# A change to a kernel

A Trainium2 kernel in Tile for eight cores. Each change is traced through the code before it is run; then its result is given, and at the end why.

## The inputs

From the reference program:

~~~python
kernel_name = 'mk_sandwich_d1_jaxref_r8_ef7f6a'
~~~

The reference program's inputs, by name, type and shape, before any split over the cores:

~~~text
L0_attn_hidden_states: bfloat16 [2, 2048, 256]
L0_attn_Wqkv: bfloat16 [4096, 256]
L0_attn_bqkv: bfloat16 [4096]
L0_attn_Wz: bfloat16 [2048, 256]
L0_attn_bz: bfloat16 [2048]
L0_attn_Wb: bfloat16 [16, 256]
L0_attn_bb: bfloat16 [16]
L0_attn_Wa: bfloat16 [16, 256]
L0_attn_ba: bfloat16 [16]
L0_attn_conv_w: bfloat16 [4096, 4]
L0_attn_conv_b: bfloat16 [4096]
L0_attn_dt_bias: bfloat16 [16]
L0_attn_A_log: bfloat16 [16]
L0_attn_norm_w: bfloat16 [128]
L0_attn_Wout: bfloat16 [256, 2048]
L0_attn_bout: bfloat16 [256]
L0_ffn_sw1: bfloat16 [128, 256]
L0_ffn_swg: bfloat16 [128, 256]
L0_ffn_sw2: bfloat16 [256, 128]
L0_ffn_rw1: bfloat16 [16, 128, 64]
L0_ffn_rwg: bfloat16 [16, 128, 64]
L0_ffn_rw2: bfloat16 [16, 64, 128]
L0_ffn_Wg: bfloat16 [16, 256]
L0_ffn_Wdown: bfloat16 [64, 256]
L0_ffn_Wup: bfloat16 [256, 64]
L0_ffn_biases: bfloat16 [16]
~~~

## The kernel

This version passes the check below. Parts that the changes do not touch are left out, as marked.

~~~python
import numpy as np
import concourse.bass as bass
from concourse import mybir
DT = mybir.dt
F32, F16, BF16 = DT.float32, DT.float16, DT.bfloat16
AF = mybir.ActivationFunctionType
ALU = mybir.AluOpType
AX = mybir.AxisListType
GROUPS = [list(range(8))]
NC = 16
G4 = ("core_b", "hbm")
def input_shard_spec():
    return {
        "L0_attn_Wz": (G4, None),
        "L0_attn_bz": (G4,),
        "L0_attn_Wb": (G4, None),
        "L0_attn_bb": (G4,),
        "L0_attn_Wa": (G4, None),
        "L0_attn_ba": (G4,),
        "L0_attn_dt_bias": (G4,),
        "L0_attn_A_log": (G4,),
        "L0_attn_Wout": (None, G4),
    }
def _table():
    p = np.arange(128)[:, None]
    f = np.arange(128)[None, :]
    ident = (p == f).astype(np.float32)
    mneg = np.where(f < p, -30000.0, 0.0).astype(np.float32)
    f32 = np.arange(32)[None, :]
    nst = np.where(f32 > p % 32, -1.0, 0.0).astype(np.float32)
    i32 = (f32 == p % 32).astype(np.float32)
    sel = np.zeros((128, 8, 128), np.float32)
    for q in range(8):
        sel[2 * q, q, :64] = 1.0
        sel[2 * q + 1, q, 64:] = 1.0
    r = p % 32
    hd = p // 32
    one = r * 0 + 1
    cols = [
        -1.0 * np.isin(r, (1, 2, 4, 5, 17, 18)),
        -1.0 * np.isin(r, (2, 5, 18)),
        -1.0 * (r < 3) + np.isin(r, (16, 17, 18)),
        1.0 * np.isin(r, (3, 4, 5)),
        1.0 * (r < 16),
        1.0 - 2.0 * (p < 4),
    ]
    cols += [1.0 * np.isin(r, (3, 4, 5)) * (hd == h) for h in range(4)]
    cols += [1.0 * np.isin(r, (0, 1, 2, 16, 17, 18)) * (hd == h) for h in range(4)]
    cols = [c.astype(np.float32) for c in cols]
    ex = np.zeros((128, 128), np.float32)
    for h in range(4):
        ex[h, 32 * h:32 * h + 16] = 1.0
        ex[4 + h, 32 * h + 16:32 * h + 32] = -1.0
    return np.ascontiguousarray(
        np.concatenate([ident] + cols + [nst, i32, ex, mneg, sel.reshape(128, 1024)], axis=1)
    )
def kernel(tc, ins, outs):
    nc = tc.nc
    A = {k[len("L0_attn_"):]: v for k, v in ins.items() if k.startswith("L0_attn_")}
    Fi = {k[len("L0_ffn_"):]: v for k, v in ins.items() if k.startswith("L0_ffn_")}
    out = outs[0]
    V, S, PE, P, SY = nc.vector, nc.scalar, nc.tensor, nc.gpsimd, nc.sync
    pid = nc.partition_id()
    g = pid % 4
    brow = (pid // 4) * 2048
    tbl = _table()
    table = nc.inline_tensor(tbl, name="ctable")
    ab = np.zeros((2, 128, 2, 128), np.float32)
    for b in range(2):
        ab[b, :, b, :] = np.eye(128)
    abt = nc.inline_tensor(ab.reshape(256, 256), name="abtable")
    from contextlib import ExitStack
    es = ExitStack()
    with es:
        cp = es.enter_context(tc.sbuf_pool(name="const", bufs=1))
        ps = es.enter_context(tc.psum_pool(name="ps", bufs=1))
        def ptile0(tag, shape, dtype=F32):
            bufs = 1
            return ps.tile(shape, dtype, name="ps" + tag, tag=tag, bufs=bufs)
        ptile = ptile0
        rot = [0]
        def rtile(shape, dtype=F32):
            rot[0] += 1
            return ptile0("CDFO"[rot[0] % 4], shape, dtype)
        cnt = [0]
        def evac(o, i):
            cnt[0] += 1
            if cnt[0] % 2:
                V.tensor_copy(o, i)
            else:
                S.activation(o, i, AF.Copy)
        B4 = [128, 4, 128]
        id16 = cp.tile([128, 128], F16, name="id16")
        idb = cp.tile([128, 128], BF16, name="idb")
        mneg = cp.tile(B4, F16, name="mneg")
        nst = cp.tile([128, 32], F16, name="nst")
        i32 = cp.tile([128, 32], F16, name="i32")
        ones_b = cp.tile([128, 128], BF16, name="ones_b")
        ones_h = cp.tile([128, 128], F16, name="ones_h")
        sel16 = cp.tile([16, 8, 128], F16, name="sel16")
        epst = cp.tile([128, 4], F32, name="epst")
        mhalf = cp.tile([128, 4], F32, name="mhalf")
        V.memset(epst[:, 0:1], 1e-5)
        V.memset(epst[:, 1:2], 1e-6)
        V.memset(epst[:, 2:3], 1.0)
        V.memset(mhalf[:], -0.5)
        V.memset(ones_b[:], 1.0)
        V.memset(ones_h[:], 1.0)
        bp = es.enter_context(tc.sbuf_pool(name="big", bufs=1))
        qk = bp.tile([128, 4, 2048], F16, name="qk")
        Kt = bp.tile([128, NC, 2, 128], F16, name="Kt")
        hT = bp.tile([128, 2, 4 + 2048], F16, name="hT")
        WTv = bp.tile([128, 2, 4, 512], F16, name="WTv")
        WzT = bp.tile([128, 2, 512], F16, name="WzT")
        gcol = bp.tile([128, NC, 4], F32, name="gcol")
        ecol = bp.tile([128, NC, 4], F16, name="ecol")
        gend = bp.tile([128, 4, NC], F32, name="gend")
        WoT = bp.tile([128, 4, 256], F16, name="WoT")
        nqe = bp.tile([128, NC, 2], F32, name="nqe")
        rw1T = bp.tile([128, 8, 128], BF16, name="rw1T")
        rwgT = bp.tile([128, 8, 128], BF16, name="rwgT")
        rw2T = bp.tile([128, 8, 128], BF16, name="rw2T")
        sw1T = bp.tile([128, 2, 128], BF16, name="sw1T")
        swgT = bp.tile([128, 2, 128], BF16, name="swgT")
        sw2T = bp.tile([128, 256], BF16, name="sw2T")
        WgT = bp.tile([128, 2, 16], BF16, name="WgT")
        WdT = bp.tile([128, 2, 128], BF16, name="WdT")
        WupT = bp.tile([128, 256], BF16, name="WupT")
        idAB = bp.tile([128, 2, 128], F16, name="idAB")
        xo = bp.tile([128, 4, 256], BF16, name="xo")
        boutr = bp.tile([1, 256], BF16, name="boutr")
        bias_b = bp.tile([128, 16], BF16, name="bias_b")
        with tc.sbuf_pool(name="p1", bufs=1, side="right") as p1, tc.sbuf_pool(name="p1w", bufs=2, side="right") as pw2:
            WTq = p1.tile([128, 2, 4, 512], F16, name="WTq")
            scol = p1.tile([128, 1], F32, name="scol")
            WabT = p1.tile([128, 2, 128], F16, name="WabT")
            idt = p1.tile([128, 334], F32, name="idt")
            idf = idt[:, 0:128]
            mcol = [idt[:, 128 + i:129 + i] for i in range(14)]
            set6 = S.preload_act_table_set("natural_log_exp_and_others")
            with tc.sbuf_pool(name="p0", bufs=1) as p0, tc.sbuf_pool(name="p0w", bufs=3) as pw:
                xb = p0.tile([128, NC, 256], BF16, name="xb")
                xflat = A["hidden_states"][:, :, :].rearrange("b s d -> (b s) d")
                for i in range(4):
                    if i == 1:
                        SY.dma_start(out=idt[:], in_=table[:, 0:334])
                    SY.dma_start(
                        out=xb[:, 4 * i:4 * i + 4, :],
                        in_=xflat[bass.ds(brow + 512 * i, 512), :].rearrange("(c p) d -> p c d", p=128),
                    )
                W8 = p0.tile([8, 256], BF16, name="W8")
                c8 = p0.tile([8, 3], BF16, name="c8")
                Wn = p0.tile([128, 12, 256], BF16, name="Wn")
                cw = p0.tile([128, 8, 4], BF16, name="cw")
                cb = p0.tile([128, 8], BF16, name="cb")
                bq = p0.tile([128, 12], BF16, name="bq")
# ... lines 157 to 162 left out
                for (o, n, base, mul) in ((0, 2, 0, 256), (2, 2, 1024, 256), (4, 4, 2048, 512)):
                    rows = bass.ds(g * mul + base, n * 128)
                    SY.dma_start(out=Wn[:, o:o + n, :], in_=A["Wqkv"][rows, :].rearrange("(c p) d -> p c d", p=128))
                    P.dma_start(out=cw[:, o:o + n, :], in_=A["conv_w"][rows, :].rearrange("(c p) d -> p c d", p=128))
                    P.dma_start(out=cb[:, o:o + n], in_=A["conv_b"][rows].rearrange("(c p) -> p c", p=128))
                    P.dma_start(out=bq[:, o:o + n], in_=A["bqkv"][rows].rearrange("(c p) -> p c", p=128))
                P.dma_start(out=bq[:, 8:12], in_=A["bz"][:].rearrange("(c p) -> p c", p=128))
                SY.dma_start(out=Wn[:, 8:12, :], in_=A["Wz"][:, :].rearrange("(c p) d -> p c d", p=128))
                tab = p0.tile([128, 128], F32, name="tab")
                tabs = p0.tile([16, 1024], F32, name="tabs")
                SY.dma_start(out=tab[:], in_=table[:, 334:462])
                SY.dma_start(out=tabs[:], in_=table[0:16, 462:1486])
                Wo = p0.tile([128, 2, 512], BF16, name="Wo")
                SY.dma_start(out=Wo[:], in_=A["Wout"][:, :].rearrange("(c p) d -> p c d", p=128))
                nw = p0.tile([128, 1], BF16, name="nw")
                SY.dma_start(out=nw[:], in_=A["norm_w"][:].unsqueeze(1))
                f1 = p0.tile([128, 16, 64], BF16, name="f1")
                fg = p0.tile([128, 16, 64], BF16, name="fg")
                f2 = p0.tile([128, 8, 128], BF16, name="f2")
                SY.dma_start(out=f1[:], in_=Fi["rw1"][:, :, :].rearrange("e h l -> h e l"))
                SY.dma_start(out=fg[:], in_=Fi["rwg"][:, :, :].rearrange("e h l -> h e l"))
                SY.dma_start(out=f2[:], in_=Fi["rw2"][:, :, :].rearrange("(q e) l h -> (e l) q h", e=2))
                s1 = p0.tile([128, 256], BF16, name="s1")
                sg = p0.tile([128, 256], BF16, name="sg")
                s2 = p0.tile([128, 2, 128], BF16, name="s2")
                wg = p0.tile([16, 256], BF16, name="wg")
                wd = p0.tile([128, 256], BF16, name="wd")
                wu = p0.tile([128, 2, 2, 64], BF16, name="wu")
                SY.dma_start(out=s1[:], in_=Fi["sw1"][:, :])
                SY.dma_start(out=sg[:], in_=Fi["swg"][:, :])
                SY.dma_start(out=s2[:], in_=Fi["sw2"][:, :].rearrange("(c p) d -> p c d", p=128))
                SY.dma_start(out=wg[:], in_=Fi["Wg"][:, :])
                SY.dma_start(out=wd[0:64, :], in_=Fi["Wdown"][:, :])
                SY.dma_start(out=wd[64:128, :], in_=Fi["Wdown"][:, :])
                for i in range(2):
                    SY.dma_start(out=wu[:, :, i, :], in_=Fi["Wup"][:, :].rearrange("(c p) d -> p c d", p=128))
                SY.dma_start(out=boutr[:], in_=A["bout"][:].unsqueeze(0))
                SY.dma_start(out=bias_b[:], in_=Fi["biases"][:].unsqueeze(0).to_broadcast([128, 16]))
                abf = p0.tile([128, 2, 128], F32, name="abf")
                SY.dma_start(out=abf[:], in_=abt[bass.ds((pid // 4) * 128, 128), :].rearrange("p (a b) -> p a b", a=2))
                SY.dma_start(out=xo[:], in_=xflat[bass.ds(brow + g * 128, 1664), :].rearrange("(r q) d -> q r d", q=128)[:, 0:13:4, :])
                V.tensor_copy(id16[:], idf)
                msel = p1.tile([128, 4], BF16, name="msel")
                V.tensor_copy(msel[:], idt[:, 134:138])
                V.memset(hT[:, :, 0:4], 0.0)
                mv = p0.tile([128, NC, 2], F32, name="mv")
                rs = p0.tile([128, NC], F32, name="rs")
                nb = p0.tile([128, NC], F32, name="nb")
                for i in range(4):
                    for c in range(4 * i, 4 * i + 4):
                        st = pw.tile([128, 6], F32, name="st")
# ... lines 214 to 221 left out
                    for c in range(4 * i, 4 * i + 4):
                        h = pw.tile([128, 256], F16, name="h")
                        if c % 2:
                            S.activation(h[:], xb[:, c, :], AF.Identity, scale=rs[:, c:c + 1], bias=nb[:, c:c + 1])
                        else:
                            V.tensor_scalar(h[:], xb[:, c, :], rs[:, c:c + 1], nb[:, c:c + 1], ALU.mult, ALU.add)
                        for hf in range(2):
# ... lines 229 to 232 left out
                ex16 = p0.tile([8, 128], F16, name="ex16")
                V.tensor_copy(ex16[:], exf)
                r8 = p0.tile([8, 4], F32, name="r8")
                junk8 = p0.tile([8, 256], BF16, name="junk8")
                S.activation(junk8[:], W8[:], AF.Copy, accum_out=r8[:, 0:1])
                V.tensor_tensor(r8[:, 1:2], c8[:, 0:1], c8[:, 1:2], ALU.add)
                V.tensor_tensor(r8[:, 1:2], r8[:, 1:2], r8[:, 0:1], ALU.subtract)
                V.tensor_scalar(r8[:, 1:2], r8[:, 1:2], 1.0 / 256, None, ALU.mult)
                W8t = p0.tile([8, 256], F16, name="W8t")
# ... lines 242 to 244 left out
                pt = ptile("C", [128, 4, 128])
# ... lines 246 to 250 left out
                Lb = p1.tile([128, 2048], BF16, name="Lb")
                Rb = p1.tile([128, 4, 2048], BF16, name="Rb")
                rmask = p1.tile([128, 512], F32, name="rmask")
# ... lines 254 to 256 left out
                rsw = p0.tile([128, 12], F32, name="rsw")
                cbf = p0.tile([128, 8], F32, name="cbf")
                Wt = p0.tile([128, 12, 256], F16, name="Wt")
                def wprep(ct0):
                    cs = slice(ct0, ct0 + 4)
                    for ct in range(ct0, ct0 + 4):
                        junk = pw.tile([128, 256], BF16, name="junk")
                        S.activation(junk[:], Wn[:, ct, :], AF.Copy, accum_out=rsw[:, ct:ct + 1])
                    V.tensor_tensor(rsw[:, cs], bq[:, cs], rsw[:, cs], ALU.subtract)
                    V.tensor_scalar(rsw[:, cs], rsw[:, cs], 1.0 / 256, None, ALU.mult)
                    for ct in range(ct0, ct0 + 4):
# ... lines 268 to 276 left out
                    for ct in range(ct0, ct0 + 4):
                        dg = pw.tile(B4, F16, name="dg")
                        P.tensor_tensor(dg[:], id16[:].unsqueeze(1).to_broadcast(B4), cw[:, ct, :].unsqueeze(2).to_broadcast(B4), ALU.mult)
                        db = pw.tile([128, 128], F16, name="db")
                        V.tensor_scalar(db[:], id16[:], cbf[:, ct:ct + 1], None, ALU.mult)
                        for hf in range(2):
                            pt = rtile(B4)
                            PE.matmul(pt[:], Wt[:, ct, 128 * hf:128 * hf + 128], dg[:], start=True, stop=False, skip_group_check=True)
                            PE.matmul(pt[:, 3, :], ones_h[:], db[:], start=False, stop=True, skip_group_check=True)
                            dst = WTq if ct < 4 else WTv
                            evac(dst[:, hf, :, 128 * (ct % 4):128 * (ct % 4) + 128], pt[:])
                wprep(0)
                gts = []
                for hv in range(4):
                    GA = pw2.tile([128, 512], F32, name="GA", bufs=4)
                    sp = pw2.tile([128, 512], F32, name="sp", bufs=4)
                    t0 = 4 + 512 * hv
                    pg = ptile("DF"[hv % 2], [128, 512])
                    for hf in range(2):
                        PE.matmul(pg[:], WabT[:, hf, :], hT[:, hf, t0:t0 + 512], start=hf == 0, stop=hf == 1)
                    S.activation(sp[:], pg[:], AF.Abs)
                    V.tensor_scalar(GA[:], pg[:], 0.0, None, ALU.max)
                    S.activation(sp[:], sp[:], AF.Exp, scale=-1.0)
                    lastg = S.activation(sp[:], sp[:], AF.Ln, bias=epst[:, 2:3])
                    gts.append((GA, sp))
                def qkproj(tt, ct):
                    rot[0] += 1
                    pq = ptile("B%d" % (rot[0] % 3), [128, 512])
                    n = 0
                    for k in range(4):
                        for hf in range(2):
                            o = 4 + 512 * tt + k - 3
                            PE.matmul(pq[:], WTq[:, hf, k, 128 * ct:128 * ct + 128], hT[:, hf, o:o + 512], start=n == 0, stop=n == 7)
                            n += 1
                    return S.activation(qk[:, ct, 512 * tt:512 * tt + 512], pq[:], AF.Silu)
                def knorm(tt):
                    tsl = slice(512 * tt, 512 * tt + 512)
                    sq = pw2.tile([128, 2, 512], BF16, name="sq")
                    V.tensor_tensor(sq[:], qk[:, 2:4, tsl], qk[:, 2:4, tsl], ALU.mult)
                    pn = ptile("A", [128, 4, 2])
                    for c in range(4):
                        for kh in range(2):
                            PE.matmul(pn[:, c, kh:kh + 1], sq[:, kh, 128 * c:128 * c + 128], ones_b[:, 0:1], start=True, stop=True)
                    nk = pw2.tile([128, 4, 2], F32, name="nk")
                    V.tensor_scalar(nk[:], pn[:], 1e-6, None, ALU.add)
                    rk = pw2.tile([128, 4, 2], F16, name="rk")
                    P.tensor_tensor(rk[:], nk[:], mhalf[:, 0:1].unsqueeze(2).to_broadcast([128, 4, 2]), ALU.pow)
                    return rk
                def kscale(tt, rk):
                    tsl = slice(512 * tt, 512 * tt + 512)
                    for kh in range(2):
                        pn = ptile("A", [128, 512])
                        for c in range(4):
                            PE.matmul(pn[:, 128 * c:128 * c + 128], rk[:, c, kh:kh + 1].to_broadcast([128, 128]), id16[:], start=True, stop=True)
                        V.tensor_tensor(qk[:, 2 + kh, tsl], qk[:, 2 + kh, tsl], pn[:], ALU.mult)
                def ktr(tt):
                    for c in range(4 * tt, 4 * tt + 4, 2):
                        pt = ptile("A", B4, F16)
                        for i in range(4):
                            PE.transpose(pt[:, i, :], qk[:, 2 + i % 2, 128 * (c + i // 2):128 * (c + i // 2) + 128], id16[:])
                        S.activation(Kt[:, c:c + 2, :, :].rearrange("p a b d -> p (a b) d"), pt[:], AF.Copy)
                def qnorm(tt):
                    tsl = slice(512 * tt, 512 * tt + 512)
                    sq = pw2.tile([128, 2, 512], BF16, name="sq")
                    S.activation(sq[:], qk[:, 0:2, tsl], AF.Square)
                    pn = ptile("A", [128, 4, 2])
                    for c in range(4):
                        for kh in range(2):
                            PE.matmul(pn[:, c, kh:kh + 1], sq[:, kh, 128 * c:128 * c + 128], ones_b[:, 0:1], start=True, stop=True)
                    V.tensor_scalar(nqe[:, 4 * tt:4 * tt + 4, :], pn[:], 1e-6, 16 * 1.28e-4, ALU.add, ALU.mult)
                with tc.issue_after(lastg.ins):
                    rks = []
                    for tt in range(5):
                        qkproj(tt % 4, 2 if tt < 4 else 0)
                        mid = qkproj(tt % 4, 3 if tt < 4 else 1)
                        if tt < 4:
                            rks.append(knorm(tt))
                        if tt:
                            with tc.issue_after(mid.ins):
                                kscale(tt - 1, rks[tt - 1])
                    for tt in range(1, 4):
# ... lines 358 to 365 left out
                pce = ptile("A", [128, 2, 64])
                pc = pce[:, 0, :].rearrange("p (a b) -> p a b", b=4)
                pe = pce[:, 1, :].rearrange("p (a b) -> p a b", a=4)
                for hv in range(4):
# ... lines 370 to 374 left out
                    Sr = pw2.tile([128, 512], BF16, name="Sr")
                    tb = pw2.tile([128, 512], BF16, name="tb")
# ... lines 377 to 382 left out
                    for h in range(4):
                        (V if h < 3 else P).tensor_scalar(Rb[:, h, hsl], Sr[:], mcol[6 + h], mcol[10 + h], ALU.mult, ALU.add)
                    for c in range(4):
                        PE.matmul(pc[:, 4 * hv + c, :], Sr[:, 128 * c:128 * c + 128], msel[:], start=True, stop=True)
# ... lines 387 to 394 left out
                nwf = p0.tile([128, 1], F32, name="nwf")
# ... lines 396 to 401 left out
                def tr_group(dst, srcs, kk=128):
                    pt = rtile([128, 4, 128], BF16)
                    for i, s in enumerate(srcs):
                        PE.transpose(pt[0:kk, i, 0:s.shape[0]], s, idb[0:s.shape[0], 0:s.shape[0]])
                    return pt
                for src, dst in ((f1, rw1T), (fg, rwgT)):
                    for q in range(2):
                        pt = tr_group(None, [src[:, 2 * j:2 * j + 2, :].rearrange("p a b -> p (a b)") for j in range(4 * q, 4 * q + 4)])
# ... lines 410 to 425 left out
            PA = p3.tile([128, NC, 4, 2, 128], F16, name="PA")
            part2 = p3.tile([128, 4, 8, 256], F16, name="part2")
            XTs = [p3.tile([128, 8, 128], F16, name="XT%d" % i) for i in range(4)]
            N1s = [p3.tile([64, 8, 64], F16, name="N1%d" % i) for i in range(3)]
# ... lines 430 to 433 left out
            Vts, Zts, Xs, Wns, Dls, tqs = {}, {}, {}, {}, {}, {}
            done = set()
            def inv(p):
                c0 = 2 * p
# ... lines 438 to 440 left out
                XT, N1 = XTs[p % 4], N1s[p % 3]
                ip = p3w if p % 3 < 2 else w2
                BT = ip.tile(X8, F16, name="BT" + iv)
                for i in range(4):
                    r = slice(32 * i, 32 * i + 32)
                    P.tensor_tensor(
                        BT[r, :, :].rearrange("p (a b) s -> p a b s", a=2), PA[r, c0:c0 + 2, :, 1, r],
                        nst[r, :].unsqueeze(1).unsqueeze(1).to_broadcast([32, 2, 4, 32]), ALU.mult)
                YX = ip.tile([128, 2, 8, 32], F16, name="YX" + iv)
                P.tensor_tensor(YX[:, 1, :, :], BT[:], i32[:].unsqueeze(1).to_broadcast(X8), ALU.add)
                Bk = ip.tile(X8, F16, name="Bk" + iv)
# ... lines 452 to 459 left out
                Bk = ip.tile(X8, F16, name="Bk" + iv)
                V.transpose(Bk[:].rearrange("p a b -> p (a b)"), YX[:, 0, :, :].rearrange("p a b -> p (a b)"))
                yield
                for rnd in range(3):
# ... lines 464 to 468 left out
                    YX2 = ip.tile([128, 2, 8, 32], F16, name="YX" + iv)
                    S.activation(YX2[:, 0, :, :], pb[:, 0, :, :], AF.Copy)
                    Bk = ip.tile(X8, F16, name="Bk" + iv)
                    V.transpose(Bk[:].rearrange("p a b -> p (a b)"), YX2[:, 0, :, :].rearrange("p a b -> p (a b)"))
                    V.tensor_tensor(YX2[:, 1, :, :], pb[:, 1, :, :], YX[:, 1, :, :], ALU.add)
                    YX = YX2
# ... lines 475 to 480 left out
                X5 = ip.tile(X8, F16, name="X5" + iv)
                V.tensor_tensor(X5[:], pb[:], YX[:, 1, :, :], ALU.add)
                T3 = ip.tile(X8, F16, name="T3" + iv)
# ... lines 484 to 492 left out
                for e, (c, h) in enumerate(e8):
                    for b in (0, 64):
                        PE.matmul(pm[b + 32:b + 64, e, :], PA[b:b + 32, c, h, 1, b + 32:b + 64], T3[b:b + 32, e, :], start=True, stop=True, tile_position=(b, b + 32))
                Mt = ip.tile(X8, F16, name="Mt" + iv)
                for b in (32, 96):
# ... lines 498 to 509 left out
                for e, (c, h) in enumerate(e8):
                    PE.matmul(pl[64:128, e, :], PA[0:64, c, h, 1, 64:128], N1[:, e, :], start=True, stop=True, tile_position=(0, 64))
                M2 = ip.tile([128, 8, 64], F16, name="M2" + iv, bufs=1)
                S.activation(M2[64:128, :, :], pl[64:128, :, :], AF.Copy)
# ... lines 514 to 518 left out
                for j in range(2):
                    c = c0 + j
                    Kb = Kt[:, c, :, :].unsqueeze(2).to_broadcast([128, 2, 2, 128])
                    Kg = p3w.tile([128, 2, 2, 128], F16, name="Kg")
# ... lines 523 to 526 left out
                    Wns[c] = p3w.tile(B4, F16, name="Wneg", bufs=5)
                    S.activation(Wns[c][:], pw_[:], AF.Copy, scale=-1.0)
                    Xs[c] = XT[:, 4 * j:4 * j + 4, :]
                    done.add(("inv", c))
                    yield
            def invs(p0_):
                while p0_ == 2 and "w2" not in done:
                    yield
                for p in range(p0_, 8, 3):
                    while p >= 4 and ("st", 2 * (p - 4) + 1) not in done:
                        yield
                    yield from inv(p)
            early = [invs(0), invs(1), invs(2)]
            with tc.issue_after(lasts.ins):
                lds = S.preload_act_table_set("natural_log_exp_and_others")
            with tc.issue_after(lds.ins):
                S.activation(gcol[:], pc, AF.Exp)
                S.activation(gend[:], pe, AF.Exp)
                for tt in range(4):
                    for c in range(4 * tt, 4 * tt + 4):
# ... lines 547 to 550 left out
                        pd = ptile("DF"[c % 2], B4)
                        PE.matmul(pd[:].rearrange("p a b -> p (a b)"), id16[:], mneg[:].rearrange("p a b -> p (a b)"), start=True, stop=False, skip_group_check=True)
                        PE.matmul(pd[:], Lb[:, ts_], Rb[:, :, ts_], start=False, stop=True, skip_group_check=True)
                        E = pw2.tile(B4, F16, name="E", bufs=3)
                        laste = S.activation(E[:], pd[:], AF.Exp)
                        V.tensor_copy(ecol[:, c, :], E[:, :, 127])
                        gs = pw2.tile([128, 2, 2, 128], F16, name="gs")
                        S.activation(gs[:], gr[:], AF.Copy)
                        for kh in range(2):
                            V.tensor_tensor(
                                PA[:, c, 2 * kh:2 * kh + 2, :, :],
                                gs[:, kh, :, :].unsqueeze(1).to_broadcast([128, 2, 2, 128]),
                                E[:, 2 * kh:2 * kh + 2, :].unsqueeze(2).to_broadcast([128, 2, 2, 128]),
                                ALU.mult,
                            )
                        for e in range(2):
                            if c >= 2 + 2 * e:
                                next(early[e])
        done.add("w2")
        w2 = es.enter_context(tc.sbuf_pool(name="w2", bufs=2, side="right", reuse_waits="tile"))
        w3 = es.enter_context(tc.sbuf_pool(name="w3", bufs=5, side="right", reuse_waits="tile"))
        fp = es.enter_context(tc.sbuf_pool(name="ffn", bufs=1, side="right", reuse_waits="tile"))
        fw = es.enter_context(tc.sbuf_pool(name="ffw", bufs=2, side="right", reuse_waits="tile"))
        def proj():
            for c in range(NC):
                while c >= 5 and ("out", c - 5) not in done:
                    yield
                with tc.issue_after(laste.ins):
                    pv = ptile("A", [128, 512])
# ... lines 580 to 585 left out
                    Vts[c] = w3.tile([128, 512], F16, name="Vt")
                    S.activation(Vts[c][:], pv[:], AF.Silu)
                    yield
                    pz = ptile("A", [128, 512])
                    for hf in range(2):
                        PE.matmul(pz[:], hT[:, hf, 4 + 128 * c:132 + 128 * c], WzT[:, hf, :], start=hf == 0, stop=hf == 1)
                    Zts[c] = w3.tile([128, 512], F16, name="Zt")
                    S.activation(Zts[c][:], pz[:], AF.Silu)
                done.add(("proj", c))
                yield
        def states():
            state = None
            for c in range(NC):
                while ("inv", c) not in done or ("proj", c) not in done:
                    yield
                while c >= 2 and ("o", c - 2) not in done:
                    yield
                ts_ = slice(128 * c, 128 * c + 128)
                X, Wn_ = Xs[c], Wns[c]
                Kb = Kt[:, c, :, :].unsqueeze(2).to_broadcast([128, 2, 2, 128])
                Kd = w2.tile([128, 2, 2, 128], F16, name="Kd")
                P.tensor_tensor(Kd[:], Kb, ecol[:, c, :].rearrange("p (a b) -> p a b", a=2).unsqueeze(3).to_broadcast([128, 2, 2, 128]), ALU.mult)
                pdl = ptile("C", B4)
                for h in range(4):
                    PE.matmul(pdl[:, h, :], X[:, h, :], Vts[c][:, 128 * h:128 * h + 128], start=h == 0, stop=state is None, skip_group_check=True)
                if state is not None:
                    for h in range(4):
                        PE.matmul(pdl[:, h, :], Wn_[:, h, :], state[:, h, :], start=False, stop=True, skip_group_check=True)
                Dl = w2.tile(B4, F16, name="Dl")
                S.activation(Dl[:], pdl[:], AF.Copy)
                tq = None
                if state is not None:
                    pqs = ptile("O", B4)
                    for kh in range(2):
                        PE.matmul(pqs[:, 2 * kh:2 * kh + 2, :], qk[:, kh, ts_], state[:, 2 * kh:2 * kh + 2, :], start=True, stop=True)
                    tq = w2.tile(B4, F16, name="tq")
                    for h in range(4):
                        S.activation(tq[:, h, :], pqs[:, h, :], AF.Copy, scale=gcol[:, c, h:h + 1])
                Dls[c], tqs[c] = Dl, tq
                yield
                if c < NC - 1:
                    pS = ptile("C", B4)
                    for h in range(4):
                        PE.matmul(pS[:, h, :], Kd[:, h // 2, h % 2, :], Dl[:, h, :], start=True, stop=True)
                    Sn = w2.tile(B4, F16, name="Sn")
                    if state is None:
                        V.tensor_copy(Sn[:], pS[:])
                    else:
                        for h in range(4):
                            V.scalar_tensor_tensor(Sn[:, h, :], state[:, h, :], gend[:, h, c:c + 1], pS[:, h, :], ALU.mult, ALU.add)
                    state = Sn
                done.add(("st", c))
                yield
        sss = {}
        def outs_():
            for c in range(NC):
                while ("st", c) not in done:
                    yield
                po = ptile("D", B4)
                if tqs[c] is not None:
                    PE.matmul(po[:], id16[:], tqs[c][:], start=True, stop=False, skip_group_check=True)
                for h in range(4):
                    PE.matmul(po[:, h, :], PA[:, c, h, 0, :], Dls[c][:, h, :], start=tqs[c] is None and h == 0, stop=True, skip_group_check=True)
                done.add(("o", c))
                ss = w2.tile([128, 4], F32, name="ss", bufs=3)
                o2 = w2.tile(B4, F16, name="o2", bufs=1)
                for h in range(4):
                    S.activation(o2[:, h, :], po[:, h, :], AF.Square, accum_out=ss[:, h:h + 1])
                V.scalar_tensor_tensor(
                    ss[:].rearrange("p (a b) -> p a b", a=2), ss[:].rearrange("p (a b) -> p a b", a=2), 16.0 / 128,
                    nqe[:, c, :].unsqueeze(2).to_broadcast([128, 2, 2]), ALU.mult, ALU.add)
                P.tensor_tensor(ss[:], ss[:], mhalf[:], ALU.pow)
                sss[c] = ss
                og = w2.tile(B4, F16, name="og")
                V.tensor_tensor(og[:], po[:], Zts[c][:].rearrange("p (h d) -> p h d", h=4), ALU.mult)
                dg = w2.tile(B4, F16, name="dg")
                V.tensor_tensor(dg[:], id16[:].unsqueeze(1).to_broadcast(B4), ss[:].unsqueeze(2).to_broadcast(B4), ALU.mult)
                yield
                pt = ptile("O", B4)
                for h in range(4):
                    PE.matmul(pt[:, h, :], og[:, h, :], dg[:, h, :], start=True, stop=True)
                oT = w2.tile(B4, F16, name="oT")
                S.activation(oT[:], pt[:], AF.Copy)
                yield
                pp = ptile("O", [128, 256])
                for h in range(4):
                    PE.matmul(pp[:], oT[:, h, :], WoT[:, h, :], start=h == 0, stop=h == 3)
                S.activation(part2[:, c // 4, c % 4::4, :], pp[:].unsqueeze(1).to_broadcast([128, 2, 256]), AF.Copy)
                done.add(("out", c))
                yield
        y3 = fp.tile([128, 3, 256], BF16, name="y3")
        def stats(src):
            st = fw.tile([128, 6], F32, name="stf")
            V.bn_stats(st[:], src)
            mvt = fw.tile([128, 2], F32, name="mvt")
            V.bn_aggr(mvt[:], st[:])
            r = fw.tile([128, 1], F32, name="rst")
            P.tensor_scalar(r[:], mvt[:, 1:2], 1e-5, None, ALU.add)
            P.tensor_tensor(r[:], r[:], mhalf[:, 0:1], ALU.pow)
            return mvt[:, 0:1], r[:]
        def ffn(rnd):
            last = rnd == 3
            tags = (
                dict(pa="F", pt="F", pr="F", pxl="F", pg="FF", pf="FF", py="FF", psh="F", pacc="F", pout="F"),
                dict(pa="F", pt="B0", pr="B1", pxl="B2", pg=("F", "F"), pf=("B0", "B1"), py=("B2", "B2"), psh="B0", pacc="B1", pout="F"),
                dict(pa="A", pt="D", pr="O", pxl="C", pg="CC", pf="DO", py=("A", "B0"), psh="B1", pacc="B2", pout="A"),
            )[max(rnd - 1, 0)]
            def ptile(key, shape, dtype=F32, i=0):
                t = tags[key]
                return ptile0(t if t in ("B0", "B1", "B2") else t[i % len(t)], shape, dtype)
            rc = fp.tile([128, 8, 256], F16, name="rc", bufs=2)
            P.tensor_copy(rc[:, 0, 0:1], sss[4 * rnd + 3][:, 0:1])
            with tc.collective(replica_groups=GROUPS, shared_outs=[rc[:]], sems=1) as cc:
                (recv,) = cc.sems
                inc = cc.remote_dma_broadcast_einops(
                    rc[:], part2[:, rnd, :, :], remote_sem=recv, rearrange="R p S f -> S p R f")
                cc.wait_inc(recv, inc, acquire=[rc[:]])
            done.add(("a2a", rnd))
            yield
            pa = ptile("pa", [128, 256])
            for s_ in range(8):
                PE.matmul(pa[:], idAB[:, s_ // 4, :], rc[:, s_, :], start=s_ == 0, stop=False)
            PE.matmul(pa[:], ones_b[0:1, :], boutr[:], start=False, stop=True)
            m, r = stats(pa[:])
            if last:
                ev3 = PA[:, 0:6, :, :, :].rearrange("p a b c d -> p (a b c d)").bitcast(BF16).rearrange("p (r f) -> p r f", r=8)
                gather(ev3, y3[:].rearrange("p a d -> p (a d)"), r)
                for b in range(2):
                    for k in range(3):
                        SY.dma_start(
                            out=out[b, 512 * k:512 * k + 512, :].rearrange("(r p) d -> p r d", p=128),
                            in_=ev3[:, 4 * b:4 * b + 4, 256 * k:256 * k + 256])
            x1 = fw.tile([128, 256], F32, name="x1")
            V.tensor_scalar(x1[:], pa[:], m, r, ALU.subtract, ALU.mult)
            V.tensor_tensor(x1[:], x1[:], xo[:, rnd, :], ALU.add)
            yield
            m, r = stats(x1[:])
            x2 = fw.tile([128, 256], F16, name="x2")
            V.tensor_scalar(x2[:], x1[:], m, r, ALU.subtract, ALU.mult)
            pt = ptile("pt", [128, 2, 128], F16)
            for hf in range(2):
                PE.transpose(pt[:, hf, :], x2[:, 128 * hf:128 * hf + 128], id16[:])
            xT = fw.tile([128, 2, 128], F16, name="xT")
            V.tensor_copy(xT[:], pt[:])
            yield
            pr = ptile("pr", [128, 16])
            for hf in range(2):
                PE.matmul(pr[:], xT[:, hf, :], WgT[:, hf, :], start=hf == 0, stop=hf == 1)
            pr_s = fw.tile([128, 16], F32, name="pr_s")
            tiny = fw.tile([128, 16], F32, name="tiny")
            S.activation(tiny[:], pr[:], AF.Square)
            V.tensor_scalar(tiny[:], tiny[:], 0.0, 1e-6, ALU.is_equal, ALU.mult)
            V.tensor_tensor(pr_s[:], tiny[:], pr[:], ALU.add)
            pb = fw.tile([128, 16], F32, name="pb")
            S.activation(pb[:], pr_s[:], AF.Silu)
            pxl = ptile("pxl", [128, 128])
            for hf in range(2):
                PE.matmul(pxl[:], WdT[:, hf, :], xT[:, hf, :], start=hf == 0, stop=hf == 1)
            xl = fw.tile([128, 128], F16, name="xl")
            S.activation(xl[:], pxl[:], AF.Copy)
            yws = []
            def experts(qh):
                ehs = []
                for j in range(2):
                    js = slice(64 * j, 64 * j + 64)
                    pg = ptile("pg", B4, i=j)
                    for q in range(4):
                        PE.matmul(pg[:, q, :], rwgT[js, 4 * qh + q, :], xl[js, :], start=True, stop=True)
                    er = fw.tile(B4, F16, name="er", bufs=2)
                    S.activation(er[:], pg[:], AF.Relu)
                    pf_ = ptile("pf", B4, i=j)
                    for q in range(4):
                        PE.matmul(pf_[:, q, :], rw1T[js, 4 * qh + q, :], xl[js, :], start=True, stop=True)
                    eh = fw.tile(B4, F16, name="eh", bufs=1)
                    V.tensor_tensor(eh[:], pf_[:], er[:], ALU.mult)
                    eh2 = fw.tile(B4, F16, name="eh2", bufs=4)
                    V.tensor_tensor(eh2[:], eh[:], er[:], ALU.mult)
                    ehs.append(eh2)
                yield
                py = ptile("py", [128, 2, 4, 64], i=qh)
                for j in range(2):
                    for q in range(4):
                        PE.matmul(py[:, j, q, :], ehs[j][:, q, :], rw2T[:, 4 * qh + q, 64 * j:64 * j + 64], start=True, stop=True)
                yws.append(py)
            def weigh(qh):
                yw = fw.tile([128, 2, 4, 64], F16, name="yw", bufs=2)
                V.tensor_tensor(
                    yw[:], yws[qh][:],
                    wt[:, 8 * qh:8 * qh + 8].rearrange("p (q j) -> p j q", j=2).unsqueeze(3).to_broadcast([128, 2, 4, 64]),
                    ALU.mult)
                yws[qh] = yw
            V.reciprocal(pr_s[:], pr_s[:])
            V.tensor_tensor(pb[:], pb[:], pr_s[:], ALU.mult)
            sel = fw.tile([128, 16], F32, name="sel")
            V.tensor_tensor(sel[:], pb[:], bias_b[:], ALU.add)
            rep = fw.tile([128, 16], F32, name="rep")
            m8 = fw.tile([128, 8], F32, name="m8")
            V.max(m8[:], sel[:])
            V.match_replace(rep[:], m8[:], sel[:], -1e30)
            V.tensor_tensor(rep[:], rep[:], sel[:], ALU.is_lt)
            V.tensor_tensor(pb[:], pb[:], rep[:], ALU.mult)
            sm = fw.tile([128, 1], F32, name="sm")
            V.tensor_reduce(sm[:], pb[:], AX.X, ALU.add)
            V.reciprocal(sm[:], sm[:])
            wt = fw.tile([128, 16], F32, name="wt")
            V.tensor_scalar(wt[:], pb[:], sm[:], 2.5, ALU.mult, ALU.mult)
            yield
            yield from experts(0)
            weigh(0)
            yield
            psh = ptile("psh", [128, 2, 128])
            for i, wT_ in enumerate((sw1T, swgT)):
                for hf in range(2):
                    PE.matmul(psh[:, i, :], wT_[:, hf, :], xT[:, hf, :], start=hf == 0, stop=hf == 1)
            shr = fw.tile([128, 128], F16, name="shr")
            S.activation(shr[:], psh[:, 1, :], AF.Relu)
            shh = fw.tile([128, 128], F16, name="shh")
            V.tensor_tensor(shh[:], psh[:, 0, :], shr[:], ALU.mult)
            V.tensor_tensor(shh[:], shh[:], shr[:], ALU.mult)
            yield
            yield from experts(1)
            weigh(1)
            yield
            pacc = ptile("pacc", [128, 128])
            n = 0
            for yw in yws:
                for j in range(2):
                    for q in range(0, 4, 2):
                        PE.matmul(pacc[:], yw[:, j, q:q + 2, :], id16[:], start=n == 0, stop=n == 7)
                        n += 1
            acc = fw.tile([128, 128], F16, name="acc")
            V.tensor_copy(acc[:], pacc[:])
            pf = ptile("pout", [128, 256])
            PE.matmul(pf[:], shh[:], sw2T[:], start=True, stop=False)
            PE.matmul(pf[:], acc[:], WupT[:], start=False, stop=True)
            m, r = stats(pf[:])
            yo = fw.tile([128, 256], F32, name="yo")
            V.tensor_scalar(yo[:], pf[:], m, r, ALU.subtract, ALU.mult)
            if not last:
                V.tensor_tensor(y3[:, rnd, :], yo[:], x1[:], ALU.add)
                return
            y = fw.tile([128, 256], BF16, name="y")
            V.tensor_tensor(y[:], yo[:], x1[:], ALU.add)
            ev = PA[:, 6:8, :, :, :].rearrange("p a b c d -> p (a b c d)").bitcast(BF16).rearrange("p (r f) -> p r f", r=8)
            gather(ev, y[:], r)
            for b in range(2):
                (SY, S)[b].dma_start(
                    out=out[b, 512 * rnd:512 * rnd + 512, :].rearrange("(r p) d -> p r d", p=128),
                    in_=ev[:, 4 * b:4 * b + 4, :])
        def gather(ev, src, after):
            P.tensor_copy(ev[:, 0, 0:1], after)
            with tc.collective(replica_groups=GROUPS, shared_outs=[ev], sems=1) as cc:
                (recv,) = cc.sems
                inc = cc.remote_dma_broadcast_einops(ev, src, remote_sem=recv, repeat="R p f -> S p R f")
                cc.wait_inc(recv, inc, acquire=[ev])
        def ffns(r0):
            for r in range(r0, 4, 2):
                while ("out", 4 * r + 3) not in done or (r > 1 and ("ffn", r - 2) not in done) or (r > 0 and ("a2a", r - 1) not in done):
                    yield
                yield from ffn(r)
                done.add(("ffn", r))
                yield
        gens = [states(), outs_(), early[0], early[1], early[2], proj(), ffns(0), ffns(1)]
        n_it = 0
        while gens:
            n_it += 1
            assert n_it < 2000
            for gg in list(gens):
                if next(gg, 0) == 0:
                    gens.remove(gg)
~~~

## The check

Each version is built for the chip and then run in the instruction-level simulator with its race detector on. The run must end, and the outputs must be finite and agree with the reference within bounds. A version can fail by a data race, a semaphore race, a deadlock, NaN or inf, wrong values, a read of memory that it has not written, or a refusal by the build. The simulator fills memory that was never written with NaN and refuses most reads of bytes that still belong to an earlier tile. Tile gives a tile its slot at its first write; tiles of one tag take their slots in the order in which the code first writes them, while other ready work may be reordered; a deadlock over slots is found when the kernel is built.

## Change 1, to the kernel above

~~~diff
--- before.py
+++ after.py
@@ -69,7 +69,7 @@
     for b in range(2):
         ab[b, :, b, :] = np.eye(128)
     abt = nc.inline_tensor(ab.reshape(256, 256), name="abtable")
-    from contextlib import ExitStack
+    from contextlib import ExitStack, nullcontext
     es = ExitStack()
     with es:
         cp = es.enter_context(tc.sbuf_pool(name="const", bufs=1))
@@ -683,12 +683,13 @@
             P.tensor_scalar(r[:], mvt[:, 1:2], 1e-5, None, ALU.add)
             P.tensor_tensor(r[:], r[:], mhalf[:, 0:1], ALU.pow)
             return mvt[:, 0:1], r[:]
+        pas = {}
         def ffn(rnd):
             last = rnd == 3
             tags = (
                 dict(pa="F", pt="F", pr="F", pxl="F", pg="FF", pf="FF", py="FF", psh="F", pacc="F", pout="F"),
                 dict(pa="F", pt="B0", pr="B1", pxl="B2", pg=("F", "F"), pf=("B0", "B1"), py=("B2", "B2"), psh="B0", pacc="B1", pout="F"),
-                dict(pa="A", pt="D", pr="O", pxl="C", pg="CC", pf="DO", py=("A", "B0"), psh="B1", pacc="B2", pout="A"),
+                dict(pa="A", pt="D", pr="O", pxl="C", pg="CC", pf="DO", py="AO", psh="A", pacc="D", pout="A"),
             )[max(rnd - 1, 0)]
             def ptile(key, shape, dtype=F32, i=0):
                 t = tags[key]
@@ -705,16 +706,9 @@
             pa = ptile("pa", [128, 256])
             for s_ in range(8):
                 PE.matmul(pa[:], idAB[:, s_ // 4, :], rc[:, s_, :], start=s_ == 0, stop=False)
-            PE.matmul(pa[:], ones_b[0:1, :], boutr[:], start=False, stop=True)
+            pas[rnd] = PE.matmul(pa[:], ones_b[0:1, :], boutr[:], start=False, stop=True)
+            done.add(("pa", rnd))
             m, r = stats(pa[:])
-            if last:
-                ev3 = PA[:, 0:6, :, :, :].rearrange("p a b c d -> p (a b c d)").bitcast(BF16).rearrange("p (r f) -> p r f", r=8)
-                gather(ev3, y3[:].rearrange("p a d -> p (a d)"), r)
-                for b in range(2):
-                    for k in range(3):
-                        SY.dma_start(
-                            out=out[b, 512 * k:512 * k + 512, :].rearrange("(r p) d -> p r d", p=128),
-                            in_=ev3[:, 4 * b:4 * b + 4, 256 * k:256 * k + 256])
             x1 = fw.tile([128, 256], F32, name="x1")
             V.tensor_scalar(x1[:], pa[:], m, r, ALU.subtract, ALU.mult)
             V.tensor_tensor(x1[:], x1[:], xo[:, rnd, :], ALU.add)
@@ -749,8 +743,9 @@
                 for j in range(2):
                     js = slice(64 * j, 64 * j + 64)
                     pg = ptile("pg", B4, i=j)
-                    for q in range(4):
-                        PE.matmul(pg[:, q, :], rwgT[js, 4 * qh + q, :], xl[js, :], start=True, stop=True)
+                    with tc.issue_after(pas[3].ins) if rnd == 2 and qh == 1 else nullcontext():
+                        for q in range(4):
+                            PE.matmul(pg[:, q, :], rwgT[js, 4 * qh + q, :], xl[js, :], start=True, stop=True)
                     er = fw.tile(B4, F16, name="er", bufs=2)
                     S.activation(er[:], pg[:], AF.Relu)
                     pf_ = ptile("pf", B4, i=j)
@@ -803,6 +798,16 @@
             V.tensor_tensor(shh[:], psh[:, 0, :], shr[:], ALU.mult)
             V.tensor_tensor(shh[:], shh[:], shr[:], ALU.mult)
             yield
+            while rnd == 2 and ("pa", 3) not in done or last and ("ffn", 2) not in done:
+                yield
+            if last:
+                ev3 = PA[:, 0:6, :, :, :].rearrange("p a b c d -> p (a b c d)").bitcast(BF16).rearrange("p (r f) -> p r f", r=8)
+                gather(ev3, y3[:].rearrange("p a d -> p (a d)"), r)
+                for b in range(2):
+                    for k in range(3):
+                        SY.dma_start(
+                            out=out[b, 512 * k:512 * k + 512, :].rearrange("(r p) d -> p r d", p=128),
+                            in_=ev3[:, 4 * b:4 * b + 4, 256 * k:256 * k + 256])
             yield from experts(1)
             weigh(1)
             yield
~~~

### Trace

1. The hunks in order.
 - Import: adds `nullcontext`.
 - `pas = {}` beside `ffn`. In the third tag dict (round 3) `py` goes from ("A","B0") to "AO", `psh` from B1 to A, `pacc` from B2 to D.
 - The last `pa` matmul is stored in `pas[rnd]`, and `("pa", rnd)` joins `done`. The block with `gather(ev3, ...)` and six output DMAs is taken out from behind `stats(pa[:])`.
 - The `pg` matmuls of round 2, `qh == 1`, are put under `tc.issue_after(pas[3].ins)`.
 - Before `experts(1)`: a new `while ... yield`, then the ev3 block, for round 3 only.

2. Python validity. The expression `tc.issue_after(pas[3].ins) if rnd == 2 and qh == 1 else nullcontext()` evaluates `pas[3]` only in round 2, second half. `pas` sits in the scope that encloses `ffn` and `experts`. `gather` is defined after `ffn` but before any `ffns` generator runs. The `with` body contains no `yield`, so the dependency block cannot leak into another generator. The kernel already uses `.ins` on values returned by `S.activation`; that `PE.matmul` also returns an object with `.ins` is the natural reading, though no unchanged line uses it on PE.

3. Can the two generators wait on each other while tracing? `ffns(0)` runs rounds 0 and 2; `ffns(1)` runs rounds 1 and 3. The loop condition parses as `(rnd == 2 and pa3 missing) or (last and ffn2 missing)`. Round 2 parks until `("pa", 3)`. Round 3 starts on `("out", 15)`, `("ffn", 1)` and `("a2a", 2)`; none needs round 2 to end. `("a2a", 2)` is added before round 2's first yield. Round 3 adds `("pa", 3)` one trip after its start, long before its own wait. The circle does not exist.

4. Trips by hand, with T the trip in which round 3 traces `pa`; `ffns(0)` comes before `ffns(1)` in `gens`.
 - T: round 2 still parked; round 3 does pa, stats, x1.
 - T+1: round 2 passes the loop and traces the pg/pf half of `experts(1)`; round 3 does stats(x1), x2, pt, xT.
 - T+2: round 2 py and `weigh(1)`; round 3 pr, pxl, wt.
 - T+3: round 2 pacc, pout, stats, the y3 write, and `("ffn", 2)`; round 3 the pg/pf half of `experts(0)`.
 - T+4: round 3 py, `weigh(0)`. T+5: psh, shh. T+6: loop passes at once, gather ev3, then `experts(1)`.
 The limit of 2000 trips is not approached by this handful.

5. Is `pas[3]` present when round 2 reads it? It is assigned on the line before `done.add(("pa", rnd))`, and round 2 reads it at T+1 after seeing that entry. The added edge points from a later-traced matmul to an earlier-traced one.

6. Could that edge deadlock across cores? `pas[3]` needs `rc` of round 3, which needs every core's `part2[:, 3]` from outs 12 to 15. Those depend on states, proj and inv, not on round 2's second expert half. `rc` has `bufs=2`: round 3 takes round 1's slot, released by round 1's `pa` matmuls, traced before `("ffn", 1)`. A PE queue held at the edge thus waits only on work traced earlier on every core, and all cores run the same order.

7. PSUM slots of round 3, one buffer per tag. A: pa, then py(0), psh, pout. pa is last read by the x1 `tensor_scalar`; py(0) by `weigh(0)`, before psh; psh by shr and the first shh multiply, before pout. O: pr, pf(j=1), py(1). In `experts(1)` pf(j=1) is read by `eh` before py's first matmul after the yield. D: pt, pf(j=0) twice, pacc; the last pf(j=0) is read by `eh` before pacc. C: pxl, then pg four times, each read by `er`. Every tile's last reader is traced before the next tile's first write, so no slot cycle arises.

8. Does round 2 share a bank with round 3 in the new overlap? Round 2 uses F, B0, B1, B2; round 3 now uses only A, C, D, O. The move of py, psh and pacc off the B tags in fact separates them. Earlier users of A, C, D, O (proj, states, outs) are finished at `("out", 15)`, as out 15 is the last of that chain. While parked, round 2 holds no PSUM: py(0) has become `yw`, psh is consumed.

9. Sizes and accumulation: py is 2·4·64 = 512 fp32, one bank; psh 256, pacc 128. In psh the group `i=0` is complete before `i=1` starts. As the PSUM page of the Trainium skill says, a `first_mm` clears bits and not data, so finished columns keep their values. pacc opens with `start=n == 0` and accumulates alone in D.

10. SBUF tags of `fw` (bufs 2) in the overlap. Long-lived in round 2: x1, xl, wt, shh, yw(0). Round 3 takes the second slot of x1, xl, wt and, at T+5, shh. `yw` has two: round 2 takes both by T+2; round 3's yw(0) comes at T+4, after pacc of round 2 (T+3) has read them. `eh2` has four, and round 3's two at T+3 follow round 2's py at T+2. No cycle there.

11. The name `r` in the moved block. It formerly came from `stats(pa[:])`; now the latest assignment in round 3 is `m, r = stats(x1[:])`. It is `[128,1]` F32 in SBUF, legal for the GpSimd copy into `ev[:, 0, 0:1]`. Slots of `rst`: pa(3) first, x1(3) second, round 2's final third in the first's slot, released by x1's arithmetic. Round 3's final is traced after the gather's read. So `r` still holds its tile's bytes at the gather, and it still follows the receipt of round 3's exchange. The value is overwritten by the gathered data, as before.

12. Is y3 complete when sent? y3[:, 2] is written at T+3, gather traced at T+6 under `("ffn", 2)` in `done`. The move makes this explicit, which the delayed round 2 would otherwise have broken: at T y3[:, 2] has no writer.

13. ev3 covers PA chunks 0 to 5: 6·1024 = 6144 = 8·768 elements. Their last readers, outs up to chunk 5, were traced long before. The collective's order stays a2a 0 to 3, ev3, ev. The acquire `cc.wait_inc(recv, inc, acquire=[ev])` precedes the output DMAs, moved along with it, so no wait lost its partner. The final ev uses chunks 6 and 7, disjoint.

14. Forecast. Deciding lines are not among those left out (inv, proj, states parts untouched). The riskiest new access is the y3 gather against round 2's late write, closed by `last and ("ffn", 2) not in done`; next is the PE edge to `pas[3]`, which only points backwards in trace order. The remaining doubt lies in the builder's treatment of that edge. A pass is expected.

Verdict before the run: it passes the check (chance of passing: 87 in 100).

### Result

The version passed the check.

## Why change 1 passed

A near version read memory that it had not written, or went out of bounds:

~~~text
concourse.bass_interp.WorkerFailure: Worker process crashed during simulation: 4 (exit code 1), 6 (exit code 1), 7 (exit code 1), 8 (exit code 1)
Worker 4 raised RuntimeError: Attempt to read data for sbuf tensor y3_1999 (id: 252) accessed memory that's potentially conflicting with
- sq_861 (line 340, id: 145)
(The other workers' errors are in this exception's `raised`, and on stderr.)
~~~

From that version to this one:

~~~diff
--- before.py
+++ after.py
@@ -715,12 +715,4 @@
             yield
             m, r = stats(x1[:])
-            if last:
-                ev3 = PA[:, 0:6, :, :, :].rearrange("p a b c d -> p (a b c d)").bitcast(BF16).rearrange("p (r f) -> p r f", r=8)
-                gather(ev3, y3[:].rearrange("p a d -> p (a d)"), r)
-                for b in range(2):
-                    for k in range(3):
-                        SY.dma_start(
-                            out=out[b, 512 * k:512 * k + 512, :].rearrange("(r p) d -> p r d", p=128),
-                            in_=ev3[:, 4 * b:4 * b + 4, 256 * k:256 * k + 256])
             x2 = fw.tile([128, 256], F16, name="x2")
             V.tensor_scalar(x2[:], x1[:], m, r, ALU.subtract, ALU.mult)
@@ -807,6 +799,14 @@
             V.tensor_tensor(shh[:], shh[:], shr[:], ALU.mult)
             yield
-            while rnd == 2 and ("pa", 3) not in done:
-                yield
+            while rnd == 2 and ("pa", 3) not in done or last and ("ffn", 2) not in done:
+                yield
+            if last:
+                ev3 = PA[:, 0:6, :, :, :].rearrange("p a b c d -> p (a b c d)").bitcast(BF16).rearrange("p (r f) -> p r f", r=8)
+                gather(ev3, y3[:].rearrange("p a d -> p (a d)"), r)
+                for b in range(2):
+                    for k in range(3):
+                        SY.dma_start(
+                            out=out[b, 512 * k:512 * k + 512, :].rearrange("(r p) d -> p r d", p=128),
+                            in_=ev3[:, 4 * b:4 * b + 4, 256 * k:256 * k + 256])
             yield from experts(1)
             weigh(1)
~~~

The place most easily broken is the ev3 exchange, which sends all three rounds of `y3`. Its last third is written only when round 2 ends, by `V.tensor_tensor(y3[:, rnd, :], yo[:], x1[:], ALU.add)`. The change parks round 2 before `experts(1)` until `("pa", 3)`, so that write is now traced several trips after round 3 traces `pa`. Tile orders a read only after writes traced before it; a read traced first does not wait for the later write.

Here the send is traced behind `while rnd == 2 and ("pa", 3) not in done or last and ("ffn", 2) not in done:`. `("ffn", 2)` is added only after round 2's `ffn` has returned, so `y3[:, 2]` already has its writer.

The near version keeps the round 2 park but traces `gather(ev3, ...)` right after `m, r = stats(x1[:])`, one trip after `pa`, when round 2 is only at the pg/pf half of `experts(1)`. The read covers bytes of `y3` not yet written, and those still count as `sq`'s, an earlier tile's: the message names `y3_1999` against `sq_861`. The message gives no index, but round 3 starts only after `("ffn", 1)` and round 2 only after `("ffn", 0)`, so the first two thirds have their writers and the third concerned is `y3[:, 2]`. The rule comes from the code's trace order and the message.

On a chip. No chip run of this version is shown, and a pass in the simulator leaves that open.

The trace in hindsight. The forecast was right. Step 12 decided it: at trip T `y3[:, 2]` has no writer, and the send, moved behind the loop with the `("ffn", 2)` term, is traced only after it has; step 4's trips (y3 at T+3, gather at T+6) recount correctly. Steps 7 and 8 hold for the new tags: round 3 uses only A, C, D, O, round 2 only F and B0 to B2. Step 11's `r` is the x1 statistic, in a slot not reused before the gather's copy. Step 2's "natural reading" of `.ins` on a PE result was a guess, which the pass settles, as it does step 14's doubt about the builder's handling of that edge. Step 8 leaves out `inv`, some of whose PSUM lines are not printed; `states` waits for `("inv", c)`, so `inv` too has ended by `("out", 15)`.

To carry over. When a change delays one generator's trace, check that every whole-buffer read in another generator is still traced after the delayed write, through a `done` entry set after that write.
